# A change to a kernel

A Trainium2 kernel in raw Bass. Each change is traced through the code before it is run; then its result is given, and at the end why.

## The inputs

From the reference program:

~~~python
kernel_name = 'mk_lm_tower_d2_tok_ids512_r4_d7c9fa'
~~~

The reference program's inputs, by name, type and shape:

~~~text
x: int32 [8, 512]
L0_tok_W: float32 [128, 8000]
L0_tok_b: float32 [128]
L0_attn_ln_g: float32 [128]
L0_attn_ln_b: float32 [128]
L0_attn_wq: float32 [128, 128]
L0_attn_bq: float32 [128]
L0_attn_wk: float32 [128, 128]
L0_attn_bk: float32 [128]
L0_attn_wv: float32 [128, 128]
L0_attn_bv: float32 [128]
L0_attn_wo: float32 [128, 128]
L0_attn_bo: float32 [128]
L0_ffn_gate_w: float32 [8, 128]
L0_ffn_w1: float32 [8, 384, 128]
L0_ffn_w3: float32 [8, 384, 128]
L0_ffn_w2: float32 [8, 128, 384]
L0_ffn_sw1: float32 [768, 128]
L0_ffn_sw3: float32 [768, 128]
L0_ffn_sw2: float32 [128, 768]
L1_attn_mu_r: float32 [128]
L1_attn_mu_k: float32 [128]
L1_attn_mu_v: float32 [128]
L1_attn_mu_w: float32 [128]
L1_attn_Wr: float32 [128, 128]
L1_attn_Wk: float32 [128, 128]
L1_attn_Wv: float32 [128, 128]
L1_attn_Wg: float32 [128, 128]
L1_attn_Ww: float32 [128, 128]
L1_attn_decay_A: float32 [128]
L1_attn_decay_B: float32 [128]
L1_attn_decay_base: float32 [128]
L1_attn_u: float32 [8, 16]
L1_attn_gn_w: float32 [128]
L1_attn_gn_b: float32 [128]
L1_attn_Wout: float32 [128, 128]
L1_ffn_Wr: float32 [128, 8]
L1_ffn_W1: float32 [8, 128, 512]
L1_ffn_b1: float32 [8, 512]
L1_ffn_W2: float32 [8, 512, 128]
L1_ffn_b2: float32 [8, 128]
~~~

## The kernel

This version passes the check below. Parts that the changes do not touch are left out, as marked.

~~~python
import concourse.bass as bass
from concourse import mybir
from contextlib import ExitStack
class Chain:
    def __init__(self, eng, sem):
        self.eng, self.sem, self.base, self.n = eng, sem, 0, 0
    def step(self, ins):
        ins.then_inc(self.sem, 1)
        self.n += 1
    def wait(self, apart=None):
        self.eng.wait_ge(self.sem, self.base + self.n)
        if apart is not None:
# ... lines 13 to 25 left out
def turns(eng, n, body, last=False):
# ... lines 27 to 31 left out
def lm_tower(nc, t, out, upto=3):
# ... lines 33 to 35 left out
    P = 128
    B, T, D = 8, 512, 128
    NT = B * T // P
    TQ = T // P
    NH, DK = 8, 16
# ... lines 41 to 45 left out
    CAP = 1024
    SH = CAP // P
    NB = NE * CAP // T
    bf16 = mybir.dt.bfloat16
    SHT = t["sw1"].shape[1] // P
    XT = (TOPK * B * T // P + NE) // (2 * TQ) * (2 * TQ)
    assert XT >= TOPK * B * T // P + NE - 1
    XG = XT // TQ
    SCALE = DK ** -0.5
    GH = 4
    NG = NH // GH
    ctx = ExitStack()
    with ctx:
        space = ctx
        def sb(name, shape, dt=fp32):
            return space.enter_context(nc.sbuf_tensor(name, shape, dt))
        def sem(name):
            return ctx.enter_context(nc.semaphore(name))
        y_rows = nc.dram_tensor("y_rows", (B * T, D), fp32, kind="Internal").ap()
        x_slots = nc.dram_tensor("x_slots", (XT * P, D), fp32, kind="Internal").ap()
        e_slots = nc.dram_tensor("e_slots", (XT * P, D), fp32, kind="Internal").ap()
        out_flat = out.rearrange("b t d -> (b t) d")
        bank = ctx.enter_context(nc.psum_tensor("bank", [P, 8, 512], fp32))
        h = sb("h", [P, NT, D])
        ident = sb("ident", [P, P])
        ident_r = sb("ident_r", [P, P], f32r)
        ones_row = sb("ones_row", [1, 512])
        half_neg = sb("half_neg", [P, NT])
        token_id = sb("token_id", [P, NT], i32)
        tok_b = sb("tok_b", [P, D])
        stats = sb("stats", [P, NT, 6])
        mv = sb("mv", [P, NT, 2])
        var_eps = sb("var_eps", [P, NT])
        rstd = sb("rstd", [P, NT])
        rstd2 = sb("rstd2", [P, NT])
        y = sb("y", [P, TQ, D])
        yT = sb("yT", [P, T])
        gate_w = sb("gate_w", [P, NE])
        w1, w3 = sb("w1", [P, NE, HID]), sb("w3", [P, NE, HID])
        w2 = sb("w2", [P, NE, HT, D])
        sw1, sw3, sw2 = sb("sw1", [P, SHT * P]), sb("sw3", [P, SHT * P]), sb("sw2", [P, SHT, D])
        tri = sb("tri", [P, NE, NE])
        gated = sb("gated", [P, 2, T])
        act = sb("act", [P, SHT + 2, T])
        lent = ExitStack()
        space = lent
# ... lines 92 to 98 stand in the diff
        spread = sb("spread", [P, 4, 4 * P], f32r)
        pick_sum = sb("pick_sum", [P, GH])
        part = sb("part", [P, 4, T], f32r)
        k_full = sb("k_full", [P, T])
        q_rows = sb("q_rows", [P, 4, T], f32r)
        qm_rows = sb("qm_rows", [P, 2, 4, T], f32r)
        k_rows = sb("k_rows", [P, 2, 4, T], f32r)
        v_tok = sb("v_tok", [P, 2, TQ, NH * 32])
        neg_max = sb("neg_max", [P, NG, TQ, GH])
        max_cols = sb("max_cols", [P, 4, TQ, P], f32r)
        probs = sb("probs", [P, 4, 2, T])
        ctx_raw = sb("ctx_raw", [P, NG, T])
        ctx_n = sb("ctx_n", [P, NG, T])
        recip = sb("recip", [P, NG * TQ * GH])
        recip_cols = sb("recip_cols", [P, NG, TQ, P])
        lent.close()
        space = ctx
        mix_w = sb("mix_w", [P, 5, D])
        wout = sb("wout", [P, D])
        vec1 = sb("vec1", [P, 10])
        keep_mu = sb("keep_mu", [P, 4])
        pick = sb("pick", [P, DK, P], f32r)
        pick_f = act[:, 0:4, :].rearrange("p k n -> p (k n)")
        head_ones = sb("head_ones", [P, P])
        head_ones_r = sb("head_ones_r", [P, P], f32r)
        lent = ExitStack()
        space = lent
        y_all, yT_all = sb("y_all", [P, NT, D]), sb("yT_all", [P, B * T])
        logit, score = sb("logit", [P, NT, NE]), sb("score", [P, NT, NE])
        top = sb("top", [P, NT])
        better, tied = sb("better", [P, NT, NE, NE]), sb("tied", [P, NT, NE, NE])
        rank_e = sb("rank_e", [P, NT, NE])
        sel = sb("sel", [P, TOPK, NT, NE])
        chosen_e = sb("chosen_e", [P, NE, NT])
        strict, all_ones = sb("strict", [P, P]), sb("all_ones", [P, P])
        goes_on = sb("goes_on", [P, NE, NT])
        total, upto_tile = sb("total", [P, NE, NT]), sb("upto_tile", [P, NE, NT])
        place_e = sb("place_e", [P, NE, NT])
        taken = sb("taken", [P, NE])
        taken_i = sb("taken_i", [P, NE], i32)
        tiles_of, tile_end, row_base = sb("tiles_of", [P, NE]), sb("tile_end", [P, NE]), sb("row_base", [P, NE])
        picked_e = sb("picked_e", [P, TOPK, NT, NE])
        row_f, row_id = sb("row_f", [P, TOPK, NT]), sb("row_id", [P, TOPK, NT], i32)
        weight = sb("weight", [P, TOPK, NT])
        tile_up = sb("tile_up", [1, XT])
        past = sb("past", [1, XT, NE])
        owner_f, owner = sb("owner_f", [1, XT]), sb("owner", [1, XT], i32)
        x_rows = sb("x_rows", [P, 2, TQ, D])
        turned = sb("turned", [P, 4, HT + 1, P])
        e_rows = sb("e_rows", [P, 2, TQ, D])
        back = sb("back", [P, 2, TQ, TOPK, D])
# ... lines 150 to 153 left out
        f2 = sb("f2", [P, 2, FT, D])
        fb1 = sb("fb1", [P, NE * FT])
        fb2_row = sb("fb2_row", [1, NE * D])
        bits = sb("bits", [P, 30], i32)
        same_e, before = sb("same_e", [P, P]), sb("before", [P, P])
# ... lines 159 to 206 left out
        picked = sb("picked", [P, 2, TQ, D])
        pickedT = sb("pickedT", [P, 2, T])
        out_rows = sb("out_rows", [P, 2, TQ, D])
# ... lines 210 to 223 left out
        s_mrow, s_qm = sem("s_mrow"), sem("s_qm")
        s_s2, s_exp, s_av = sem("s_s2"), sem("s_exp"), sem("s_av")
        s_ctx, s_sum, s_rec, s_bc, s_cn = sem("s_ctx"), sem("s_sum"), sem("s_rec"), sem("s_bc"), sem("s_cn")
        s_o = sem("s_o")
        s_bvar, s_brstd = sem("s_bvar"), sem("s_brstd")
        s_by, s_byt, s_bytc = sem("s_by"), sem("s_byt"), sem("s_bytc")
        s_logit, s_logc, s_escore = sem("s_logit"), sem("s_logc"), sem("s_escore")
        s_zeroed, s_cleared, s_routing = sem("s_zeroed"), sem("s_cleared"), sem("s_routing")
        s_before, s_total, s_rows, s_owner = sem("s_before"), sem("s_total"), sem("s_rows"), sem("s_owner")
        s_dispatch = sem("s_dispatch")
        s_gu, s_silu, s_actv, s_ye, s_yec = sem("s_gu"), sem("s_silu"), sem("s_actv"), sem("s_ye"), sem("s_yec")
        s_xload = [sem("s_xload0"), sem("s_xload1")]
        s_estore = [sem("s_estore0"), sem("s_estore1")]
        s_eup, s_esilu, s_eact, s_tr, s_trc = sem("s_eup"), sem("s_esilu"), sem("s_eact"), sem("s_tr"), sem("s_trc")
        s_edown, s_erows = sem("s_edown"), sem("s_erows")
        s_back = [sem("s_back0"), sem("s_back1")]
        s_added = sem("s_added")
        s_cvar, s_crstd = sem("s_cvar"), sem("s_crstd")
        s_cy, s_cyt, s_cytc, s_star = sem("s_cy"), sem("s_cyt"), sem("s_cytc"), sem("s_star")
        s_mix, s_proj, s_hi, s_lo = sem("s_mix"), sem("s_proj"), sem("s_hi"), sem("s_lo")
        s_mu, s_w, s_sig, s_vsum = sem("s_mu"), sem("s_w"), sem("s_sig"), sem("s_vsum")
        s_vb, s_vbc, s_kv, s_kb = sem("s_vb"), sem("s_vbc"), sem("s_kv"), sem("s_kb")
        s_scan, s_both, s_term, s_acc = sem("s_scan"), sem("s_both"), sem("s_term"), sem("s_acc")
        s_gm, s_gmr, s_gvar, s_grstd, s_on, s_co = (sem("s_gm"), sem("s_gmr"), sem("s_gvar"), sem("s_grstd"),
                                                    sem("s_on"), sem("s_co"))
        s_wkv = sem("s_wkv")
        s_weights1, s_weights2 = sem("s_weights1"), sem("s_weights2")
        s_dvar, s_drstd = sem("s_dvar"), sem("s_drstd")
        s_dy, s_dyt, s_dytc = sem("s_dy"), sem("s_dyt"), sem("s_dytc")
        s_dl, s_dlc = sem("s_dl"), sem("s_dlc")
        s_spread, s_ptop, s_ptopt, s_etop, s_ebias, s_top = (sem("s_spread"), sem("s_ptop"), sem("s_ptopt"), sem("s_etop"),
                                                             sem("s_ebias"), sem("s_top"))
        s_pexp, s_psum = sem("s_pexp"), sem("s_psum")
        s_cnt, s_tot = sem("s_cnt"), sem("s_tot")
        s_up, s_gelu, s_fo = sem("s_up"), sem("s_gelu"), sem("s_fo")
        s_ystore = [sem("s_ystore0"), sem("s_ystore1")]
        s_slots, s_slotst, s_zero = sem("s_slots"), sem("s_slotst"), sem("s_zero")
        s_entry, s_hot, s_hotc, s_lists = sem("s_entry"), sem("s_hot"), sem("s_hotc"), sem("s_lists")
        s_load = [sem("s_load0"), sem("s_load1")]
        s_gather = [sem("s_gather0"), sem("s_gather1")]
        s_scatter = [sem("s_scatter0"), sem("s_scatter1")]
        s_xt, s_xtc, s_wy, s_now = sem("s_xt"), sem("s_xtc"), sem("s_wy"), sem("s_now")
        WEIGHTS1 = [(pick_f, t["pick"]), (mix_w[:, :, :], t["mix_w"].rearrange("m c d -> c m d")), (wout[:, :], t["wout"]),
                    (vec1[:, :], t["vec1"]), (head_ones[:, :], t["head_ones"])]
        WEIGHTS2 = [(router[:, :], t["router"]),
                    (fb1[:, :], t["fb1"]), (fb2_row[:, :], t["fb2"]), (bits[:, :], t["bits"]),
                    (same_e[:, :], t["head_ones"]), (before[:, :], t["before"]), (tile_no[:, :], t["tile_no"]),
# ... lines 271 to 277 stand in the diff
                    (w3[:, :, :], t["w3"].rearrange("e d f -> d e f")),
                    (w2[:, :, :, :], t["w2"].rearrange("e (k p) d -> p e k d", p=P)),
                    (sw1[:, :], t["sw1"]), (sw3[:, :], t["sw3"]),
                    (sw2[:, :, :], t["sw2"].rearrange("(k p) d -> p k d", p=P)),
                    (tri[:, :, :], t["tri"].partition_broadcast(P))]
        ROUTING = [(strict[:, :], t["strict"]), (tile_up[:, :], t["tile_up"])]
        zero_rows = act[:, 0:3, :].rearrange("p k n -> p (k n)")[:, 0:XT * D // 8]
        consts_in = (s_const, 16 * len(CONSTS))
        def phase_end(eng, n):
            eng.nop().then_inc(s_phase[n], 1)
            eng.wait_ge(s_phase[n], 4)
        def maxima(p, hh):
# ... lines 290 to 295 stand in the diff
            for dst, src in CONSTS:
                sp.dma_start(dst, src).then_inc(s_const, 16)
            for b in range(B):
                sp.wait_ge(s_emb[b], 16 * TQ)
            for dst, src in WEIGHTS0:
                sp.dma_start(dst, src).then_inc(s_weights0, 16)
            sp.wait_ge(s_zeroed, 1)
            sp.dma_start(x_slots.rearrange("(p n r) d -> p n (r d)", p=P, n=8),
                         zero_rows[:, None, :].broadcast_to([P, 8, XT * D // 8])).then_inc(s_cleared, 16)
            sp.wait_ge(s_phase[0], 4)
            for dst, src in ROUTING:
                sp.dma_start(dst, src).then_inc(s_routing, 16)
            for dst, src in WEIGHTS1[1:]:
                sp.dma_start(dst, src).then_inc(s_weights1, 16)
            sp.wait_ge(s_dispatch, 16 * TOPK * NT)
            def load_rows(i, par):
                g = 2 * i + par
                wait(sp, s_tr, TQ * (g - 1))
                sp.dma_start(x_rows[:, par, :, :], x_in[:, ds(g * TQ, TQ), :]).then_inc(s_xload[par], 16)
            def store_rows(g, par):
                sp.wait_ge(s_erows, g + 1)
                sp.dma_start(e_out[:, ds(g * TQ, TQ), :], e_rows[:, par, :, :]).then_inc(s_estore[par], 16)
            x_in, e_out = (a.rearrange("(t p) d -> p t d", p=P) for a in (x_slots, e_slots))
            def tiles(i):
                for par in range(2):
                    load_rows(i, par)
                    if not isinstance(i, int) or i:
                        store_rows(2 * i + par - 2, par)
            turns(sp, XG // 2, tiles)
            for par in range(2):
                store_rows(XG - 2 + par, par)
            for par in range(2):
                sp.wait_ge(s_estore[par], 16 * (XG // 2 + par))
            sp.wait_ge(s_phase[1], 4)
            sp.dma_start(*WEIGHTS1[0]).then_inc(s_weights1, 16)
            if upto < 3:
                sp.wait_ge(s_phase[upto], 4)
                sp.dma_start(out.rearrange("b (j p) d -> p (b j) d", p=P), h[:, :, :]).then_inc(s_out, 16)
                sp.wait_ge(s_out, 16)
                return
            sp.wait_ge(s_phase[2], 4)
            for dst, src in WEIGHTS2:
                sp.dma_start(dst, src).then_inc(s_weights2, 16)
            sp.dma_start(out.rearrange("b (j p) d -> p (b j) d", p=P), h[:, :, :]).then_inc(s_out, 16)
            rows = y_rows.rearrange("(j p) d -> p j d", p=P)
            for b in range(B):
                sp.wait_ge(s_dy, b + 1)
# ... lines 343 to 358 left out
        def _(pool):
# ... lines 360 to 418 left out
            def turn(b, bg, par):
                for e in range(DK):
# ... lines 421 to 427 left out
                    elif bg is not None:
# ... lines 429 to 456 left out
                pool.wait_ge(s_lists, 1)
                wait(pool, s_xt, n - 1)
                if not (isinstance(n, int) and n < 4):
                    pool.nop().then_inc(s_apart_pool, 1)
                    pool.wait_ge(s_scatter[m % 2], 16 * TQ * (2 * i + m // 2 - 1))
                pool.nop().then_inc(s_apart_pool, 1)
                pool.tensor_copy(now_id[:, m, :], list_id[:, ds(n * TQ, TQ)]).then_inc(s_now, 1)
                pool.wait_ge(s_now, n + 1)
                pool.nop().then_inc(s_apart_pool, 1)
                for q in range(TQ):
                    pool.indirect_dma_start(
                        out=picked[:, m % 2, q, :], out_offset=None, in_=y_rows,
                        in_offset=bass.IndirectOffsetOnAxis(ap=now_id[:, m, q:q + 1], axis=0),
                        bounds_check=B * T - 1, oob_is_err=False).then_inc(s_gather[m % 2], 16)
            def scatter(i, m):
                n = 4 * i + m
                if m % 2 == 0:
                    for half in range(2):
                        wait(pool, s_scatter[half], 16 * TQ * (2 * i + m // 2))
                        pool.nop().then_inc(s_apart_pool, 1)
                pool.wait_ge(s_wy, n + 1)
                pool.nop().then_inc(s_apart_pool, 1)
                for q in range(TQ):
                    pool.indirect_dma_start(
                        out=out_flat, out_offset=bass.IndirectOffsetOnAxis(ap=now_id[:, m % 4, q:q + 1], axis=0),
                        in_=out_rows[:, m % 2, q, :], in_offset=None, bounds_check=B * T - 1,
                        compute_op=ALU.add).then_inc(s_scatter[m % 2], 16)
            for par in range(2):
                pool.wait_ge(s_ystore[par], 16 * B // 2)
            pool.wait_ge(s_out, 16)
            def experts(i):
                for m in range(4):
                    gather(i, m)
                    if not (isinstance(i, int) and m < 2):
                        scatter(i, m - 2)
            turns(pool, NE // 2, experts)
            scatter(NE // 2, -2)
            scatter(NE // 2, -1)
            phase_end(pool, 5)
        @block.scalar
        def _(act_e):
            act_e.wait_ge(*consts_in)
            def turn(by, bx, par):
                for u in range(NU2):
                    if by is not None:
                        exponentials(by, u)
# ... lines 503 to 513 stand in the diff
            def exponentials(b, u):
                a = u // 2
                act_e.wait_ge(s_s2, NU2 * b + u + 1)
                if a >= 2:
                    act_e.wait_ge(s_av, 8 * b + a - 1)
                s = 4 + 2 * (u % 2)
                nc.scalar.activation(probs[:, u % 4, :, :], bank[:, s:s + 2, :], ACT.Exp,
                                     scale=SCALE).then_inc(s_exp, 1)
            def contexts_out(b, g):
                act_e.wait_ge(s_av, 8 * b + 4 * g + 4)
                nc.scalar.activation(ctx_raw[:, g, :], bank[:, 1, :], ACT.Copy).then_inc(s_ctx, 1)
            def rows_of_heads(b, par, p):
                wait(act_e, s_qm, 4 * b)
                act_e.wait_ge(s_rep, 8 * b + 2 * p + 1)
                nc.scalar.activation(q_rows[:, p, :], bank[:, 2, :], ACT.Copy).then_inc(s_repc, 1)
                act_e.wait_ge(s_rep, 8 * b + 2 * p + 2)
                nc.scalar.activation(k_rows[:, par, p, :], bank[:, 3, :], ACT.Identity,
                                     bias=vec[:, 4:5]).then_inc(s_repc, 1)
            turn(None, 0, 1)
            with act_e.Fori(0, B // 2 - 1) as i:
                turn(2 * i, 2 * i + 1, 0)
                turn(2 * i + 1, 2 * i + 2, 1)
            turn(B - 2, B - 1, 0)
            turn(B - 1, None, 1)
            phase_end(act_e, 0)
            if upto < 1:
                return
            act_e.wait_ge(s_weights0, 16 * len(WEIGHTS0))
            for b in range(B):
                act_e.wait_ge(s_byt, b + 1)
                nc.scalar.activation(yT_all[:, b * T:(b + 1) * T], bank[:, 2 + b % 2, :], ACT.Copy).then_inc(s_bytc, 1)
            act_e.wait_ge(s_logc, 1)
            nc.scalar.activation(score[:, :, :], score[:, :, :], ACT.Exp).then_inc(s_escore, 1)
            def shared(b0, b1):
                with act_e.Fori(b0, b1) as b:
                    for n in range(SHT):
                        act_e.wait_ge(s_gu, SHT * b + n + 1)
                        if n >= 2:
                            act_e.wait_ge(s_actv, SHT * b + n - 1)
                        nc.scalar.activation(gated[:, n % 2, :], bank[:, 2 + 2 * (n % 2), :],
                                             ACT.Silu).then_inc(s_silu, 1)
            def tiles(i):
                for m in range(8):
                    n = 8 * i + m
                    act_e.wait_ge(s_eup, n + 1)
                    wait(act_e, s_eact, n - 1)
                    nc.scalar.activation(gated[:, m % 2, 0:HID], bank[:, 2 + 2 * (m % 2), 0:HID],
# ... lines 561 to 582 left out
            def turn(b, bx, par):
                for e in range(DK):
# ... lines 585 to 588 left out
                    if bx is not None and e in READY:
                        READY[e](bx, 1 - par)
# ... lines 591 to 661 left out
        def _(dve):
# ... lines 663 to 667 left out
            v.memset(ones_row[:, :], 1.0).then_inc(s_setup, 1)
# ... lines 669 to 672 left out
            def embedded(b):
# ... lines 674 to 676 left out
                ch.link(v.tensor_tensor(hb, hb, tok_b[:, None, :].broadcast_to([P, TQ, D]), ALU.add))
# ... lines 678 to 695 left out
            def turn(by, bx, par):
                def ready(f, *a):
                    if bx is not None:
                        f(bx, *a)
                def finish(f):
                    if by is not None:
                        f(by)
# ... lines 703 to 718 left out
            def heads_in(b, par):
# ... lines 720 to 735 left out
                v.tensor_tensor(v_tok[:, par, :, :].rearrange("p q (h c) -> p q h c", c=32)[:, :, :, 0:DK],
                                bank[:, 0, :].rearrange("p (q h d) -> p q h d", q=TQ, h=NH),
                                bv[:, :].rearrange("p (h d) -> p h d", h=NH)[:, None, :, :]
# ... lines 739 to 762 left out
            def reciprocals(b):
                dve.wait_ge(s_sum, b + 1)
                ch.link(v.reciprocal(recip[:, :], bank[:, 1, 0:NG * TQ * GH]))
                v.tensor_copy(recip_cols[:, :, :, :].rearrange("p g q (a c) -> p (g q a) c", a=GH),
                              recip[:, :, None].broadcast_to([P, NG * TQ * GH, 32])).then_inc(s_rec, 1)
            def divide(b):
                for g in range(NG):
                    dve.wait_ge(s_bc, 2 * b + g + 1)
                    v.tensor_tensor(ctx_n[:, g, :], ctx_raw[:, g, :], bank[:, 1 - g, :], ALU.mult).then_inc(s_cn, 1)
# ... lines 772 to 941 left out
            def turn(b, bx, bg, par):
                for e in range(DK):
                    if b is not None:
# ... lines 945 to 947 left out
                        elif bg is not None:
# ... lines 949 to 951 left out
                    if bx is not None and e in READY:
                        READY[e](bx, 1 - par)
# ... lines 954 to 1121 left out
            ch.link(v.tensor_tensor(w_c[:, :], w_rest[:, :], w_b[:, :], ALU.subtract))
            wide = [P, 2 * P, SH]
            ch.link(v.tensor_tensor(in_hi[:, :, :], slot_hi[:, :, None].broadcast_to(wide),
                                    count_up[:, None, 0:SH].broadcast_to(wide), ALU.is_equal))
            v.tensor_scalar(entry[:, :, 0, :], in_hi[:, :, :], row_no[:, :], None, ALU.mult)
            for n, a in enumerate((tile_no, w_a, w_b, w_c)):
                last = v.tensor_tensor(entry[:, :, 1 + n, :], in_hi[:, :, :], a[:, :, None].broadcast_to(wide),
                                       ALU.mult)
            last.then_inc(s_entry, 1)
            by_chunk = slot_lo[:, :].rearrange("p (k c) -> p k c", c=NC)
            def one_hots(c, par):
                wait(dve, s_hotc, 2 * NE * (c - 1))
                v.tensor_tensor(onehot[:, par, :, :], by_chunk[:, :, ds(c, 1)].broadcast_to([P, 2 * NE, P]),
                                count_up[:, None, :].broadcast_to([P, 2 * NE, P]),
                                ALU.is_equal).then_inc(s_hot, 1)
            def two_chunks(i):
                for par in range(2):
                    one_hots(2 * i + par, par)
            turns(dve, NC // 2, two_chunks)
            dve.wait_ge(s_hotc, 2 * NE * NC)
            ch.link(v.tensor_copy(list_raw[:, :, :, :].rearrange("p e a s -> p (e a s)"),
                                  bank[:, 2, 0:NE * 5 * SH]))
            ch.link(v.scalar_tensor_tensor(list_f[:, :, :], list_raw[:, :, 1, :], float(P), list_raw[:, :, 0, :],
                                           ALU.mult, ALU.add))
            ch.step(v.tensor_copy(list_id[:, :].rearrange("p (e s) -> p e s", e=NE), list_f[:, :, :]))
            ch.link(v.tensor_tensor(list_w[:, :, :], list_raw[:, :, 2, :], list_raw[:, :, 3, :], ALU.add))
            ch.link(v.tensor_tensor(list_w[:, :, :], list_w[:, :, :], list_raw[:, :, 4, :], ALU.add))
            dve.nop().then_inc(s_lists, 1)
            phase_end(dve, 4)
            lw = list_w[:, :, :].rearrange("p e s -> p (e s)")
            def experts(i):
                for m in range(4):
                    n = 4 * i + m
                    dve.wait_ge(s_fo, n + 1)
                    wait(dve, s_scatter[m % 2], 16 * TQ * (2 * i + m // 2))
                    for q in range(TQ):
                        last = v.tensor_scalar(out_rows[:, m % 2, q, :], bank[:, 6 + m % 2, q * P:(q + 1) * P],
                                               lw[:, ds(n * TQ + q, 1)], None, ALU.mult)
                    last.then_inc(s_wy, 1)
            turns(dve, NE // 2, experts)
            phase_end(dve, 5)
        @block.tensor
        def _(te):
            te.wait_ge(*consts_in)
            te.wait_ge(s_setup, 5)
            mm = te.matmul
# ... lines 1168 to 1174 stand in the diff
                        if u == 0:
                            turn_tokens(bx)
                        elif u == 1:
                            project(bx)
                        elif u < 6:
                            rows_of_heads(bx, u - 2)
                        else:
                            if u == 15:
                                max_rows(bx, None, 0)
                            scores1(bx, 1 - par, range(2 * (u - 6), 2 * (u - 5)))
                if by is not None:
                    contexts(by, par, 7)
                if bx is not None:
                    max_rows(bx, None, 1)
                    scores1(bx, 1 - par, range(20, 24))
# ... lines 1190 to 1204 stand in the diff
                wait(te, s_qm, 4 * b)
                for q in range(TQ):
                    last = te.transpose(bank[:, 0, q * P:(q + 1) * P], y[:, q, :], ident[:, :])
                last.then_inc(s_yt, 1)
            def project(b):
                te.wait_ge(s_ytc, b + 1)
                wait(te, s_max, NU1 * b)
                mm(bank[:, 2, :], wq[:, :], yT[:, :], start=True, stop=True).then_inc(s_qkv, 1)
                mm(bank[:, 3, :], wk[:, :], yT[:, :], start=True, stop=True).then_inc(s_qkv, 1)
                for q in range(TQ):
                    last = mm(bank[:, 0, q * P:(q + 1) * P], yT[:, q * P:(q + 1) * P], wv[:, :],
                              start=True, stop=True)
                last.then_inc(s_qkv, 1)
            def rows_of_heads(b, p):
                for to_k in range(2):
                    n = 2 * p + to_k
                    te.wait_ge(s_split, 2 * b + 1 + to_k)
                    if n >= 2:
                        te.wait_ge(s_repc, 8 * b + n - 1)
                    for lo in range(2):
                        last = mm(bank[:, 2 + to_k, :], spread[:, 2 * to_k + lo, p * P:(p + 1) * P],
                                  part[:, 2 * to_k + lo, :], start=(lo == 0), stop=(lo == 1))
                    last.then_inc(s_rep, 1)
            def scores1(b, par, units):
                for m in units:
                    g, h4, qt = m // NQ, (m % NQ) // TQ, m % TQ
                    if m == 0:
                        te.wait_ge(s_repc, 8 * b + 8)
                    if m >= 2:
                        te.wait_ge(s_max, NU1 * b + m - 1)
                    p, r = 2 * g + h4 // 2, 64 * (h4 % 2)
                    mm(bank[:, 2 + m % 2, :], q_rows[r:r + 64, p, qt * P:(qt + 1) * P],
                       k_rows[r:r + 64, par, p, :], start=True, stop=True).then_inc(s_s1, 1)
            def max_rows(b, by, p):
                te.wait_ge(s_m, 2 * b + p // 2 + 1)
                if p == 0:
                    te.wait_ge(s_v, b + 1)
                elif p == 2 and by is not None:
                    te.wait_ge(s_cn, 2 * by + 2)
                else:
                    te.wait_ge(s_qm, 4 * b + p)
                for q in range(TQ):
                    last = mm(bank[:, 0, q * P:(q + 1) * P], max_cols[:, p, q, :], ident_r[:, :],
                              start=True, stop=True)
                last.then_inc(s_mrow, 1)
            def scores2(b, par, u):
                g, kt, pp = u // 8, (u % 8) // 2, u % 2
                p = 2 * g + pp
                te.wait_ge(s_qm, 4 * b + p + 1)
                if u >= 2:
                    te.wait_ge(s_exp, NU2 * b + u - 1)
                for hh in range(2):
                    r = 64 * hh
                    last = mm(bank[:, 4 + 2 * (u % 2) + hh, :], k_rows[r:r + 64, par, p, kt * P:(kt + 1) * P],
                              qm_rows[r:r + 64, par, p, :], start=True, stop=True)
                last.then_inc(s_s2, 1)
            def contexts(b, par, a):
                g, kt = a // 4, a % 4
                te.wait_ge(s_exp, NU2 * b + 2 * a + 2)
                if a == 0:
                    te.wait_ge(s_qm, 4 * b + 4)
                elif a == 4:
                    te.wait_ge(s_ctx, 2 * b + g)
                for h4 in range(GH):
                    last = mm(bank[32 * h4:32 * h4 + 32, 1, :],
                              v_tok[:, par, kt, g * P + 32 * h4:g * P + 32 * h4 + 32],
                              probs[:, (2 * a) % 4 + h4 // 2, h4 % 2, :],
                              start=(kt == 0), stop=(kt == TQ - 1), tile_position=(0, 32 * h4))
                last.then_inc(s_av, 1)
            def sums(b):
                te.wait_ge(s_ctx, 2 * b + 2)
                for g in range(NG):
                    for q in range(TQ):
                        last = mm(bank[:, 1, (g * TQ + q) * GH:(g * TQ + q + 1) * GH],
                                  ctx_raw[:, g, q * P:(q + 1) * P], pick_sum[:, :], start=True, stop=True)
                last.then_inc(s_sum, 1)
            def broadcast_recips(b, bx):
                te.wait_ge(s_rec, b + 1)
                if bx is not None:
                    te.wait_ge(s_qm, 4 * bx + 2)
                for g in range(NG):
                    for q in range(TQ):
                        last = mm(bank[:, 1 - g, q * P:(q + 1) * P], recip_cols[:, g, q, :], ident[:, :],
                                  start=True, stop=True)
                    last.then_inc(s_bc, 1)
            def output(b):
                te.wait_ge(s_cn, 2 * b + 2)
# ... lines 1292 to 1299 stand in the diff
                turn(2 * i, 2 * i + 1, 0)
                turn(2 * i + 1, 2 * i + 2, 1)
            turn(B - 2, B - 1, 0)
            turn(B - 1, None, 1)
            phase_end(te, 0)
            if upto < 1:
                return
            te.wait_ge(s_weights0, 16 * len(WEIGHTS0))
            te.wait_ge(s_routing, 16 * len(ROUTING))
            for b in range(B):
                te.wait_ge(s_by, b + 1)
                if b >= 2:
                    te.wait_ge(s_bytc, b - 1)
                for q in range(TQ):
                    last = te.transpose(bank[:, 2 + b % 2, q * P:(q + 1) * P], y_all[:, b * TQ + q, :], ident[:, :])
                last.then_inc(s_byt, 1)
            te.wait_ge(s_bytc, B)
            for j in range(NT):
                last = mm(bank[:, 1, j * NE:(j + 1) * NE], yT_all[:, j * P:(j + 1) * P], gate_w[:, :],
                          start=True, stop=True)
            last.then_inc(s_logit, 1)
            te.wait_ge(s_before, 1)
            te.wait_ge(s_setup, 7)
            taken_all = chosen_e[:, :, :].rearrange("p e j -> p (e j)")
            mm(bank[:, 7, 0:NE * NT], strict[:, :], taken_all, start=True, stop=True)
            mm(bank[:, 0, 0:NE * NT], all_ones[:, :], taken_all, start=True, stop=True).then_inc(s_total, 1)
            def shared(b):
                for k in range(SHT):
                    c = slice(k * P, (k + 1) * P)
                    if k >= 2:
                        te.wait_ge(s_actv, SHT * b + k - 1)
                    g = 2 + 2 * (k % 2)
                    yT_b = yT_all[:, ds(b * T, T)]
                    mm(bank[:, g, :], sw1[:, c], yT_b, start=True, stop=True)
                    mm(bank[:, g + 1, :], sw3[:, c], yT_b, start=True, stop=True).then_inc(s_gu, 1)
                te.wait_ge(s_actv, SHT * b + SHT)
                for q in range(TQ):
                    for k in range(SHT):
                        last = mm(bank[:, 6, q * P:(q + 1) * P], act[:, k, q * P:(q + 1) * P],
                                  sw2[:, k, :], start=(k == 0), stop=(k == SHT - 1))
                last.then_inc(s_ye, 1)
            def expert_of(n):
                return te.value_load(owner[0:1, ds(n, 1)], min_val=0, max_val=NE - 1)
            def up(n, m):
                te.wait_ge(s_trc, n + 1)
                te.nop().then_inc(s_apart_te, 1)
                e = expert_of(n)
# ... lines 1347 to 1405 left out
            def turn(b, bx, bg, par):
                for e in range(DK):
                    if b is not None:
# ... lines 1409 to 1414 left out
                        elif bg is not None:
# ... lines 1416 to 1418 left out
                    if bx is not None and e in READY:
                        READY[e](bx, 1 - par)
# ... lines 1421 to 1518 left out
            mm(bank[:, 5, 0:1], top_row[:, :, :].rearrange("p e c -> p (e c)"), ones_row[:, 0:1],
# ... lines 1520 to 1559 left out
                        last = te.transpose(bank[:, m % 2, q * P:(q + 1) * P], picked[:, m % 2, q, :], ident[:, :])
                    last.then_inc(s_xt, 1)
                    if not (isinstance(i, int) and m == 0):
                        down_block(i, m - 1)
                    te.wait_ge(s_xtc, n + 1)
                    te.wait_ge(s_load[x], 32 * (i + 1))
                    for k in range(FT):
                        mm(bank[:, 2 + k, :], f1[:, x, k * P:(k + 1) * P], pickedT[:, m % 2, :],
                           start=True, stop=True).then_inc(s_up, 1)
            def down_block(i, m):
                n = 4 * i + m
                x, expert = (m // 2) % 2, 2 * i + (m // 2)
                te.wait_ge(s_gelu, FT * n + FT)
                wait(te, s_wy, n - 1)
                for q in range(TQ):
                    o = bank[:, 6 + m % 2, q * P:(q + 1) * P]
                    for k in range(FT):
                        mm(o, act[:, FT * (m % 2) + k, q * P:(q + 1) * P], f2[:, x, k, :], start=(k == 0), stop=False)
                    last = mm(o, ones_row[:, 0:P], fb2_row[:, ds(D * expert, D)], start=False, stop=True)
                last.then_inc(s_fo, 1)
            turns(te, NE // 2, experts)
            down_block(NE // 2, -1)
            phase_end(te, 5)
def host_layout(x):
    import numpy as np
    f = np.float32
    c = np.ascontiguousarray
    D, NH, DK, T = 128, 8, 16, 512
    def pad_heads(w):
        o = np.zeros((w.shape[0], 2, 4, 32), f)
        o[..., :DK] = w.reshape(w.shape[0], 2, 4, DK)
        return o.reshape(w.shape[0], 256)
    pos = np.arange(T, dtype=f)[:, None]
    div = np.exp(np.arange(0, DK, 2, dtype=f) * f(-(np.log(10000.0) / DK)))
    ang = pos * div[None, :]
    pe = np.stack([np.sin(ang), np.cos(ang)], axis=-1).reshape(T, DK).astype(f)
    spread = np.zeros((128, 4, 4, 2, 64), f)
    for p in range(4):
        for hh in range(2):
            for d in range(DK):
                src = (2 * p + hh) * DK + d
                spread[src, 0, p, hh, [d, 2 * DK + d]] = 1
                spread[src, 1, p, hh, DK + d] = 1
                spread[src, 2, p, hh, [d, DK + d]] = 1
                spread[src, 3, p, hh, 2 * DK + d] = 1
    ones_rows = np.zeros((2, 64), f)
    ones_rows[:, 3 * DK:3 * DK + 2] = 1
# ... lines 1607 to 1612 stand in the diff
    head = np.arange(128) // DK
    head_ones = (head[:, None] == head[None, :]).astype(f)
    pick_e = np.zeros((128, DK, 128), f)
    for e in range(DK):
        pick_e[:, e, :] = head_ones * (np.arange(128) % DK == e)[:, None]
    tri = np.tril(np.ones((8, 8), f), -1).reshape(1, 64)
    return {
        "x": c(x["x"].reshape(32, 128).T),
        "emb": c(x["L0_tok_W"].T),
        "tok_b": x["L0_tok_b"],
        "vec": vec,
# ... lines 1624 to 1631 stand in the diff
        "gate_w": c(x["L0_ffn_gate_w"].T),
        "w1": c(x["L0_ffn_w1"].transpose(0, 2, 1)), "w3": c(x["L0_ffn_w3"].transpose(0, 2, 1)),
        "w2": c(x["L0_ffn_w2"].transpose(0, 2, 1)),
        "sw1": c(x["L0_ffn_sw1"].T), "sw3": c(x["L0_ffn_sw3"].T), "sw2": c(x["L0_ffn_sw2"].T),
        "tri": tri.reshape(64),
        "strict": np.triu(np.ones((128, 128), f), 1),
        "tile_up": np.arange(72, dtype=f).reshape(1, 72),
        "mix_w": c(np.stack([x["L1_attn_" + n].T for n in ("Wr", "Wk", "Wv", "Ww", "Wg")])),
        "wout": c(x["L1_attn_Wout"].T),
        "vec1": c(np.stack([x["L1_attn_" + n].reshape(-1) for n in
                            ("mu_r", "mu_k", "mu_v", "mu_w", "decay_A", "decay_B", "decay_base", "u",
                             "gn_w", "gn_b")], axis=1)),
        "pick": pick_e.reshape(128, 2048),
        "head_ones": head_ones,
        "router": x["L1_ffn_Wr"], "f1": x["L1_ffn_W1"], "f2": x["L1_ffn_W2"],
        "fb1": c(x["L1_ffn_b1"].reshape(32, 128).T), "fb2": x["L1_ffn_b2"].reshape(1, 1024),
        "bits": np.tile((1 << np.arange(29, -1, -1)).astype(np.int32), (128, 1)),
        "tile_no": c(np.tile((2 * np.arange(16)[None, None, :] + np.arange(2)[:, None, None]
                              + np.zeros((2, 8, 16))).reshape(1, 256).astype(f), (128, 1))),
        "count_up": np.tile(np.arange(128, dtype=f), (128, 1)),
        "row_no": np.arange(128, dtype=f).reshape(128, 1),
        "before": c(head_ones * np.triu(np.ones((128, 128), f), 1)),
    }
def kernel(**inputs):
    import numpy as _np
    import concourse.bacc as _bacc
    from concourse import mybir as _mybir
    from concourse.bass_utils import run_bass_kernel_spmd as _run
    nc = _bacc.Bacc("TRN2", target_bir_lowering=False, num_devices=1)
    laid = host_layout({k: _np.asarray(v) for k, v in inputs.items()})
    arrays = {f"in_{k}": v for k, v in laid.items()}
    aps = {k: nc.dram_tensor(f"in_{k}", v.shape, _mybir.dt.from_np(v.dtype), kind="ExternalInput").ap()
           for k, v in laid.items()}
    out = nc.dram_tensor("out", (8, 512, 128), _mybir.dt.float32, kind="ExternalOutput").ap()
    lm_tower(nc, aps, out)
    r = _run(nc, [arrays], core_ids=[0])
    return r.results[0]["out"]
~~~

## The check

Each version is built for the chip and then run in the instruction-level simulator with its race detector on. The run must end, and the outputs must be finite and agree with the reference within bounds. A version can fail by a data race, a semaphore race, a deadlock, NaN or inf, wrong values, a read of memory that it has not written, or a refusal by the build. The simulator fills memory that was never written with NaN and refuses most reads of bytes that still belong to an earlier tile.

## Change 1, to the kernel above

~~~diff
--- before.py
+++ after.py
@@ -92,7 +92,6 @@
         vec = sb("vec", [P, 8])
         wq, wk, wv = sb("wq", [P, D]), sb("wk", [P, D]), sb("wv", [P, D])
         wo = sb("wo", [P, NG, D])
-        bo_row = sb("bo_row", [1, D])
         bv = sb("bv", [P, D])
         pe = sb("pe", [P, T])
         spread_f = sb("spread_f", [P, 4, 4 * P])
@@ -271,7 +270,7 @@
                     (count_up[:, :], t["count_up"]), (row_no[:, :], t["row_no"])]
         CONSTS = [(vec[:, :], t["vec"]), (ident[:, :], t["ident"]), (wq[:, :], t["wq"]), (wk[:, :], t["wk"]),
                   (wv[:, :], t["wv"]), (wo[:, :, :], t["wo"].rearrange("g p n -> p g n")),
-                  (bo_row[:, :], t["bo"]), (bv[:, :], t["bv"].partition_broadcast(P)),
+                  (bv[:, :], t["bv"].partition_broadcast(P)),
                   (pe[:, :], t["pe"]), (spread_f[:, :, :], t["spread"]), (pick_sum[:, :], t["pick_sum"]),
                   (tok_b[:, :], t["tok_b"].partition_broadcast(P)), (token_id[:, :], t["x"])]
         WEIGHTS0 = [(gate_w[:, :], t["gate_w"]), (w1[:, :, :], t["w1"].rearrange("e d f -> d e f")),
@@ -290,6 +289,7 @@
             return 64 * hh + 3 * DK
         NQ = GH * TQ
         NU1, NU2 = NG * NQ, NG * TQ * 2
+        EARLY = 4
         block = ctx.enter_context(nc.Block())
         @block.sync
         def _(sp):
@@ -503,11 +503,13 @@
                         if u == 9:
                             contexts_out(by, 0)
                     if bx is not None:
-                        if u == 0:
+                        if u == EARLY - 1:
                             act_e.wait_ge(s_yt, bx + 1)
                             nc.scalar.activation(yT[:, :], bank[:, 0, :], ACT.Identity, bias=vec[:, 1:2],
                                                  scale=vec[:, 0:1]).then_inc(s_ytc, 1)
-                        elif 2 <= u < 6:
+                            rows_of_heads(bx, 1 - par, 0)
+                            rows_of_heads(bx, 1 - par, 1)
+                        elif EARLY <= u < EARLY + 2:
                             rows_of_heads(bx, 1 - par, u - 2)
                 if by is not None:
                     contexts_out(by, 1)
@@ -1168,7 +1170,8 @@
             def turn(by, bx, par):
                 for u in range(NU2):
                     if by is not None:
-                        scores2(by, par, u)
+                        if u >= EARLY:
+                            scores2(by, par, u)
                         if u >= 3 and u % 2:
                             contexts(by, par, (u - 3) // 2)
                     if bx is not None:
@@ -1190,15 +1193,19 @@
                 if by is not None:
                     sums(by)
                 if bx is not None:
+                    scores2(bx, 1 - par, 0)
                     scores1(bx, 1 - par, range(24, 28))
                 if by is not None:
                     broadcast_recips(by, bx)
                 if bx is not None:
+                    scores2(bx, 1 - par, 1)
                     scores1(bx, 1 - par, range(28, 32))
+                    scores2(bx, 1 - par, 2)
                     max_rows(bx, by, 2)
                 if by is not None:
                     output(by)
                 if bx is not None:
+                    scores2(bx, 1 - par, 3)
                     max_rows(bx, by, 3)
             def turn_tokens(b):
                 te.wait_ge(s_y, b + 1)
@@ -1292,8 +1299,7 @@
                 for q in range(TQ):
                     o = bank[:, 1, q * P:(q + 1) * P]
                     for g in range(NG):
-                        mm(o, ctx_n[:, g, q * P:(q + 1) * P], wo[:, g, :], start=(g == 0), stop=False)
-                    last = mm(o, ones_row[:, 0:P], bo_row[:, :], start=False, stop=True)
+                        last = mm(o, ctx_n[:, g, q * P:(q + 1) * P], wo[:, g, :], start=(g == 0), stop=(g == NG - 1))
                 last.then_inc(s_o, 1)
             turn(None, 0, 1)
             with te.Fori(0, B // 2 - 1) as i:
@@ -1607,6 +1613,8 @@
     pick = np.zeros((128, 4), f)
     for j in range(4):
         pick[32 * j + DK, j] = 1
+    wo = pad_heads(x["L0_attn_wo"]).T
+    wo[DK] = x["L0_attn_bo"]
     zero = np.zeros(D, f)
     vec = c(np.stack([x["L0_attn_ln_g"], x["L0_attn_ln_b"], x["L0_attn_bq"], x["L0_attn_bk"],
                       ones_rows.reshape(-1), zero, zero, zero], axis=1))
@@ -1624,8 +1632,8 @@
         "ident": np.eye(128, dtype=f),
         "wq": c(x["L0_attn_wq"].T), "wk": c(x["L0_attn_wk"].T),
         "wv": c(x["L0_attn_wv"].T),
-        "wo": c(pad_heads(x["L0_attn_wo"]).T.reshape(2, 128, 128)),
-        "bo": x["L0_attn_bo"].reshape(1, D), "bv": x["L0_attn_bv"],
+        "wo": c(wo.reshape(2, 128, 128)),
+        "bv": x["L0_attn_bv"],
         "pe": c(np.tile(pe.T, (NH, 1))),
         "spread": spread.reshape(128, 4, 512),
         "pick_sum": pick,
~~~

### Trace

1. The hunks, in order.
 - Tile `bo_row` [1,128] goes from the lent space, and its entry goes from `CONSTS`.
 - `EARLY = 4` is added.
 - ScalarE `turn`: the `yT` activation moves from u=0 to u=3, head rows 0 and 1 follow it at u=3, and rows 2 and 3 stay at u=4 and 5 (banks 0, 2, 3; `s_yt`, `s_ytc`, `s_rep`, `s_repc`).
 - TensorE `turn`: `scores2(by, par, u)` runs only for u >= 4. Units 0 to 3 of `bx` run in the tail of the preceding turn (banks 4 to 7; `s_s2`, `s_exp`, `s_qm`).
 - `output`: the bias matmul goes, and `stop` moves to g = NG-1 (bank 1).
 - Host: `wo[DK]` takes the bias, and key "bo" goes.

2. The constants. `consts_in = (s_const, 16 * len(CONSTS))` follows the shorter list. Both printed uses of `bo_row` are gone, as is the host key. The tile had 512 bytes per partition in the lent space, so only later lent addresses fall by 512. Tensors that reuse that space, such as `mix_w`, are loaded by `WEIGHTS1[1:]` after `sp.wait_ge(s_phase[0], 4)`. `WEIGHTS0` goes, in the printed entries, to tiles allocated before the lent space. Nothing new overlaps.

3. Does the folded bias give the same value? `pad_heads(w).T` has 256 rows, and row 16 is group 0, head 0, column 16, a padding row. After `wo.reshape(2,128,128)` and "g p n -> p g n" it is `wo[16, 0, :]`. The product then needs `ctx_n[16, 0, :]` to be 1. `pick[32 * j + DK, j] = 1` makes `sums` take row 32j+16 of `ctx_raw` as the softmax sum. `recip_cols` repeats each head's reciprocal over 32 columns, and `broadcast_recips` puts it on partitions 32a..32a+31. So `ctx_n[16, 0]` is sum times 1/sum, equal to 1 up to fp32 rounding. The memset of column 16 of `v_tok` is left out, but `pick_sum` is meaningful only if that column is ones. Group 1 adds nothing, since its row 16 of `wo` stays zero.
 The transposed array is a writable view of a fresh array, so the assignment is legal. Flags are start at g=0 and stop at g=1, and each q is a completed group on its own columns. The Trainium skill's page "PSUM — Partial Sum Buffer" says a later `first_mm` clears bits and not data, so finished columns survive.

4. Values of the early units. NU2 = 2·4·2 = 16. Units 0 to 3 have g=0 and p = 0, 1, 0, 1. They wait on `s_qm` 4bx+1, 4bx+2, 4bx+1, 4bx+2; u=2 and u=3 also wait on `s_exp` 16bx+1 and 16bx+2.
 Parity: `turn(None, 0, 1)` calls with 1-par = 0, and `turn(0, 1, 0)` then uses par = 0 for batch 0. So `k_rows` and `qm_rows` halves agree. `k_rows` is complete, as `scores1` at m=0 waited for `s_repc` 8bx+8. The last batch gets its early units in `turn(B-2, B-1, 0)`, and `turn(B-1, None, 1)` skips u < 4. Every unit runs once, in order, so the `s_s2` counts are unchanged.

5. Can u=0 or u=1, without an `s_exp` wait, overwrite banks 4 to 7 under ScalarE's reads for `by`? Exponentials 14 and 15 read banks 4,5 and 6,7. `contexts(by, par, 7)` precedes and has `te.wait_ge(s_exp, NU2 * b + 2 * a + 2)` = 16by+16. All sixteen are done, so this closes. u=2 reuses banks 4,5 after `s_exp` 16bx+1, u=3 reuses 6,7 after 16bx+2, and u=4 in the next turn waits for 16bx+3. All match the exponential that reads that pair of banks.
 The printed phase-0 code uses banks 4 to 7 only for `scores2`; interleaved `scores1` uses 2,3, `sums` 1, `broadcast_recips` 0,1, and `max_rows` 0. Row tiles 0 and 64 of one unit write different banks, so the row-tile hazard is not met.

6. Could exponentials, running earlier, overwrite `probs` still being read? Units 0 to 3 of bx use slots 0 to 3 and have no `s_av` wait for a < 2. ScalarE ends the preceding turn with `contexts_out(by, 1)`, which waits `s_av` 8by+8, after the final context matmul. So all slots are free. u=4 waits `s_av` 8b+1, after contexts 0 read slots 0 and 1.

7. Does the tail of TensorE's turn deadlock? The wait `s_qm` 4bx+1 before u=0 was already met by `max_rows(bx, None, 1)`, which waits for the same value. 4bx+2 before u=1 was met by `broadcast_recips(by, bx)`. In the first turn `by` is None, so u=1 makes that wait itself, after `scores1` up to 27: the same place in the sequence, and `max_rows` for p=1 was issued earlier. VectorE's exact order is left out, but it meets the same value at that place in other turns.
 u=2 waits for exponential 0 of bx. ScalarE, once past `contexts_out(by, 1)`, enters the next turn, whose first action is `exponentials(bx, 0)` needing `s_s2` 16bx+1, already issued. u=3 needs exponential 1, whose unit 1 is issued before. Batch 0: TensorE before its `Fori` waits on ScalarE inside its own; `act_e.Fori` and `te.Fori` are loops of one engine, with no printed barrier between them.

8. Does the head of the next turn deadlock? ScalarE: exponentials 0, 1, 2, 3, then `yT`, then rows 0 and 1. Unit 3 was issued in the preceding tail, and nothing in these four depends on the new turn. TensorE: u=0 `turn_tokens`; u=1 `project` waits `s_ytc`, given after exponential 3; u=2 rows 0; u=3 `contexts(by, par, 0)` needs `s_exp` 16by+2 and `s_qm` 4by+4, then rows 1, needing `s_repc` 8bx+1 and 8bx+2.
 ScalarE gives those from rows 0, inside its u=3 step, then waits `s_rep` 8bx+3 and 8bx+4, which TensorE issues. At u=4 TensorE's `scores2(by, par, 4)` needs `s_exp` 16by+3, done. ScalarE's exponential 4 needs `s_av` 8by+1, from contexts 0 at u=3. u=5: `contexts` 1 needs 16by+4, done. Middle trip u=9: unit 9 needs exponential 7, and exponential 9 needs contexts 2 (at u=7). No cycle appears.

9. Do the moved ScalarE writes lose an ordering? `yT` goes later, and its former reader `project(by)` lies before units ScalarE has waited on. Bank 0 is rewritten by `project` only after `s_ytc`. `q_rows` keeps `wait(act_e, s_qm, 4 * b)`. The `k_rows` half 1-par was last read by `scores2(by-1)`, and ScalarE has consumed `s_s2` for all those units. The removed `scores2` waits at u = 0 and 1 (`s_qm` 4by+1, 4by+2) are weaker than `turn_tokens`' `s_qm` 4bx = 4by+4, so no later TensorE instruction loses cover. Bank 1 at contexts 0 still has its own `s_qm` 4b+4 wait.

10. Weighing. No fault was found. Left-out lines of VectorE's turn could hold an order that is not visible. The riskiest new access is unit 0 of bx writing banks 4,5 with no `s_exp` wait of its own; `te.wait_ge(s_exp, NU2 * b + 2 * a + 2)` in `contexts(by, par, 7)` closes it. The forecast is a pass.

Verdict before the run: it passes the check (chance of passing: 89 in 100).

### Result

The version passed the check.

## Why change 1 passed

A near version deadlocked:

~~~text
DeadlockException: Deadlock detected!
simulate(): machine quiescent with 34 timeline(s) still parked — deadlock:
  core 0 I-1647: parked on SemWait { wait: SyncWait { sync_type: semaphore, id: 130, ant_name: Some("s_yt"), wait_mode: sem_ge_reg, wait_value: None, wait_reg: Some("Activation_tmp_1644") }, receive_overhead_ns: 8 }
  core 0 I-3098: parked on SemWait { wait: SyncWait { sync_type: semaphore, id: 140, ant_name: Some("s_mrow"), wait_mode: sem_ge_imm, wait_value: Some(4), wait_reg: None }, receive_overhead_ns: 7 }
[cut]
~~~

From that version to this one:

~~~diff
--- before.py
+++ after.py
@@ -504,9 +504,11 @@
                             contexts_out(by, 0)
                     if bx is not None:
-                        if u == 0:
+                        if u == EARLY - 1:
                             act_e.wait_ge(s_yt, bx + 1)
                             nc.scalar.activation(yT[:, :], bank[:, 0, :], ACT.Identity, bias=vec[:, 1:2],
                                                  scale=vec[:, 0:1]).then_inc(s_ytc, 1)
-                        elif 2 <= u < 6:
+                            rows_of_heads(bx, 1 - par, 0)
+                            rows_of_heads(bx, 1 - par, 1)
+                        elif EARLY <= u < EARLY + 2:
                             rows_of_heads(bx, 1 - par, u - 2)
                 if by is not None:
~~~

The change moves units 0 to 3 of the next batch into TensorE's tail, so that tail now also waits on ScalarE work of the following turn (`sums` already waited there on `s_ctx` of the current one). `scores2(bx, 1 - par, 3)` needs `te.wait_ge(s_exp, NU2 * b + u - 1)` = 16bx+2, which is exponential 1 of bx. ScalarE runs that exponential in the following turn.

That turn also waits for `s_yt`. TensorE increments it in `turn_tokens` only after finishing the tail. Since both engines run their streams in order, ScalarE must pass exponential 1 before it waits there.

`if u == EARLY - 1:` keeps this right. Exponentials 0 to 3 come first, and they need only the four units already in the tail, with no `s_av` wait.

The near version had `if u == 0:`. ScalarE ran exponential 0, then parked on `s_yt` (I-1647, wait value in a register). Likely TensorE stood at unit 3 of batch 0 needing `s_exp` 2; its entry is not in the part shown. `max_rows(bx, by, 3)` follows that unit, so the fourth `s_mrow` increment never came. I-3098, parked on `s_mrow` at 4, agrees.

Head rows 0 and 1 had to move too. Row 0 at u=2 would wait on `s_rep`, which depends on `s_ytc` from the later activation (not run). The rule, that a wait must not precede work its setter needs, comes from the code; the message confirms it.

On a chip. No chip run of this version is shown, and a pass in the simulator leaves that open.

The trace in hindsight. The forecast was right. Steps 7 and 8 decided it: step 7 found that unit 3 needs exponential 1, and step 8 that exponentials 0 to 3 precede the `yT` wait and need nothing from the new turn. Step 10 ranked the write of banks 4 and 5 as riskiest; the near run shows the tighter place was the `s_yt` wait. Step 3's ones column of `v_tok` and step 7's VectorE order rested on left-out lines; the pass settles both for the simulator.

To carry over. When work of the next turn is hoisted into an engine's tail and waits there on another engine, check that the other engine reaches the awaited increment before any wait of its own that is met only after that tail.
